# A change to a kernel

A Trainium2 kernel in Tile. Each change is traced through the code before it is run; then its result is given, and at the end why.

## The inputs

From the reference program:

~~~python
kernel_name = 'mk_xattn_ffn_d1_seqx_r8_18c863'
~~~

The reference program's inputs, by name, type and shape:

~~~text
x: float32 [8, 128, 512]
ctx_4096: float32 [8, 128, 512]
mask_1x1xSxS2_bk0: bool [1, 1, 128, 128]
L0_xattn_Wq: float32 [512, 4096]
L0_xattn_Wk: float32 [512, 1024]
L0_xattn_Wv: float32 [512, 1024]
L0_xattn_Wo: float32 [4096, 512]
L0_ffn_w1: float32 [1376, 512]
L0_ffn_w2: float32 [1376, 512]
L0_ffn_w3: float32 [512, 1376]
~~~

## The kernel

This version passes the check below.

~~~python
import math
from contextlib import ExitStack
import numpy as np
import concourse.bass as bass
import concourse.tile as tile
from concourse import mybir
from concourse.masks import make_identity
from concourse._compat import with_exitstack
F32 = mybir.dt.float32
F32R = mybir.dt.float32r
BF16 = mybir.dt.bfloat16
I32 = mybir.dt.int32
U8 = mybir.dt.uint8
AF = mybir.ActivationFunctionType
ALU = mybir.AluOpType
AX = mybir.AxisListType
P = 128
B, T, D = 8, 128, 512
NH, NKV, HD = 32, 8, 128
G = NH // NKV
H = 1376
KT = D // P
NHT = (H + P - 1) // P
EPS = 1e-5
ATTN_MULT = 0.08838834764831845
CAP = 30.0
BLK = 64
NF4 = np.array(
    [-1.0, -0.6961928009986877, -0.5250730514526367, -0.39491748809814453,
     -0.28444138169288635, -0.18477343022823334, -0.09105003625154495, 0.0,
     0.07958029955625534, 0.16093020141124725, 0.24611230194568634,
     0.33791524171829224, 0.44070982933044434, 0.5626170039176941,
     0.7229568362236023, 1.0], dtype=np.float32)
BOUNDS = (NF4[:-1] + NF4[1:]) * np.float32(0.5)
BIG = 2.0 ** 100
NEG = [i for i in range(15) if NF4[i] < 0]
POS = [i for i in range(15) if NF4[i + 1] > 0]
def tables():
    e = np.arange(0, HD, 2, dtype=np.float32)
    inv = (np.float32(1.0) / np.float32(10000.0) ** (e / np.float32(HD))).astype(np.float32)
    phase = np.arange(T, dtype=np.float32)[:, None] * inv[None, :]
    phase = np.tile(phase, (1, 2)).T
    cos, sin = np.cos(phase).astype(np.float32), np.sin(phase).astype(np.float32)
    sgn = sin.copy()
    sgn[:HD // 2] *= -1
    bias = np.array([np.nextafter(BOUNDS[i], np.float32(np.inf)) if i in NEG else -BOUNDS[i]
                     for i in range(15)] + [0], dtype=np.float32) * np.float32(BIG)
    return (np.ascontiguousarray(np.stack([cos, sgn])),
            np.ascontiguousarray(np.broadcast_to(bias, (P, 16))))
@with_exitstack
def block_kernel(ctx: ExitStack, tc: tile.TileContext, x, ctxt, mask, wq, wk, wv, wo, w1, w2, w3,
                 rope_tab, nf_bias, out):
    nc = tc.nc
    V, S, Q, E = nc.vector, nc.scalar, nc.gpsimd, nc.tensor
    cp = ctx.enter_context(tc.tile_pool(name="const", bufs=1))
    dram = ctx.enter_context(tc.tile_pool(name="dram", bufs=1, space=bass.MemoryType.DRAM))
    ps = ctx.enter_context(tc.tile_pool(name="ps", bufs=2, space=bass.MemoryType.PSUM))
    tp = ctx.enter_context(tc.tile_pool(name="tp", bufs=2))
    nf = ctx.enter_context(tc.tile_pool(name="nf", bufs=2))
    xp = ctx.enter_context(tc.tile_pool(name="xp", bufs=2))
    ctx.enter_context(tc.manual_schedule())
    def bank(tag, name):
        shape = [P, 1024 if tag == "pv" else 512]
        return ps.tile(shape, F32, tag=tag, name=name, bufs=2 if tag == "q" else 1)[:, :512]
    w12t_d = dram.tile([NHT, 2, P, 2, KT, P], F32, name="w12t_d")
    kr_d = dram.tile([NKV, 2, P, 512], F32, name="kr_d")
    v_d = dram.tile([NKV, P, B, HD], F32, name="v_d")
    dq3_d = dram.tile([P, 4 * H], F32, name="dq3_d")
    ident = cp.tile([P, P], F32, name="ident")
    make_identity(nc, ident)
    warm = bank("pv", "warm")
    for k in range(16):
        E.transpose(warm[:, k % 4 * P:(k % 4 + 1) * P], ident, ident)
    tab = cp.tile([P, 2, T], F32, name="tab")
    bias = cp.tile([P, 16], F32, name="bias")
    acc = [cp.tile([P, D], F32, name=f"acc{b}") for b in range(B)]
    def rsqrt(v, y, n, name):
        i = tp.tile([P, n], I32, tag="rs_i", name=f"i_{name}")
        t = tp.tile([P, n], F32, tag="rs_t", name=f"t_{name}")
        V.tensor_single_scalar(i, v.bitcast(I32), 1, op=ALU.logical_shift_right)
        V.tensor_scalar(y.bitcast(I32), i, -1.0, float(0x5F3759DF), ALU.mult, ALU.add)
        for _ in range(4):
            V.tensor_tensor(t, y, y, ALU.mult)
            V.scalar_tensor_tensor(t, t, -0.5, v, ALU.mult, ALU.mult)
            V.scalar_tensor_tensor(y, t, 1.5, y, ALU.add, ALU.mult)
    class LayerNorm:
        def __init__(self, bs, name):
            self.bs, self.name = list(bs), name
            self.mv = tp.tile([P, len(self.bs), 2], F32, tag="ln_mv", name=f"mv_{name}")
        def sums(self, b):
            st = tp.tile([P, 6], F32, tag="ln_st", name=f"st_{self.name}_{b}")
            V.bn_stats(st, acc[b])
            V.bn_aggr(self.mv[:, self.bs.index(b)], st)
        def finish(self):
            n = len(self.bs)
            self.y = tp.tile([P, n], F32, tag="ln_y", name=f"y_{self.name}")
            v = tp.tile([P, n], F32, tag="ln_v", name=f"v_{self.name}")
            V.tensor_single_scalar(v, self.mv[:, :, 1], EPS, op=ALU.add)
            rsqrt(v, self.y, n, self.name)
        def rows(self, b, tag="xn"):
            i = self.bs.index(b)
            xn = tp.tile([P, D], F32, tag=tag, name=f"xn_{self.name}_{b}")
            V.tensor_scalar(xn, acc[b], self.mv[:, i, 0:1], self.y[:, i:i + 1], ALU.subtract, ALU.mult)
            return xn
    def split(hi, lo, src, engine):
        S.copy(hi, src)
        engine.tensor_tensor(lo, src, hi, ALU.subtract)
    def transposed(hi, lo, src, name, tag):
        pt = bank(tag, f"pt_{name}")
        for k in range(KT):
            E.transpose(pt[:, k * P:(k + 1) * P], src[:, k * P:(k + 1) * P], ident)
        return lambda: split(hi, lo, pt.rearrange("p (k t) -> p k t", k=KT), V)
    def product(out, pairs):
        n = len(pairs)
        for i, ((ah, al), (bh, bl)) in enumerate(pairs):
            E.matmul(out, ah, bl, start=i == 0, stop=False)
            E.matmul(out, ah, bh, start=False, stop=False)
            E.matmul(out, al, bh, start=False, stop=i == n - 1)
    class Unit:
        def __init__(self, i):
            self.i, self.h, self.u = i, i if i < NHT else None, i - NHT
            self.n = 1024 if i < NHT else min(1024, 4 * H - self.u * 1024)
            self.nb = self.n // BLK
        def load(self):
            w = self.w = nf.tile([P, 1024], F32, tag="nf_w", name=f"w_{self.i}")[:, :self.n]
            if self.h is None:
                lo = self.u * 1024
                nc.sync.dma_start(w, w3.rearrange("(p e) h -> p (e h)", e=4)[:, lo:lo + self.n])
                return
            rows = slice(self.h * P, min(H, self.h * P + P))
            n = rows.stop - rows.start
            if n < P:
                Q.memset(w, 0.0)
            for j, src in enumerate((w1, w2)):
                nc.sync.dma_start(w[:n, j * D:(j + 1) * D], src[rows])
        def blocks(self, ap):
            return ap.rearrange("p (b k) -> p b k", k=BLK)
        def each(self, ap):
            return ap.unsqueeze(2).to_broadcast([P, self.nb, BLK])
        def scale(self):
            self.a = nf.tile([P, 16], F32, tag="nf_a", name=f"na_{self.i}")[:, :self.nb]
            r = self.r = nf.tile([P, 16], F32, tag="nf_r", name=f"nr_{self.i}")[:, :self.nb]
            V.tensor_reduce(self.a, self.blocks(self.w), AX.X, ALU.max, apply_absolute_value=True)
            V.tensor_single_scalar(r, self.a, 2.0 ** -126, op=ALU.max)
            V.reciprocal(r, r)
        def normalize(self):
            w = self.blocks(self.w)
            Q.tensor_tensor(w, w, self.each(self.r), ALU.mult)
        def bound(self, i):
            m = nf.tile([P, 1024], BF16, tag="nf_m", name=f"nm_{self.i}_{i}", bufs=3)[:, :self.n]
            up = i in POS
            S.activation(m, self.w, AF.Relu, bias=bias[:, i:i + 1], scale=BIG if up else -BIG)
            step = float(NF4[i + 1] - NF4[i])
            if i == NEG[-1]:
                self.c = ps.tile([P, 1024], F32, tag="c", name=f"nc_{self.i}", bufs=1)[:, :self.n]
                V.tensor_single_scalar(self.c, m, step, op=ALU.min)
            else:
                V.scalar_tensor_tensor(self.c, m, step, self.c, ALU.min,
                                       ALU.subtract if i == POS[0] else ALU.add)
        def finish(self):
            V.tensor_tensor(self.blocks(self.w), self.blocks(self.c), self.each(self.a), ALU.mult)
            if self.h is None:
                lo = self.u * 1024
                nc.sync.dma_start(dq3_d[:, lo:lo + self.n], self.w)
            else:
                to_store.extend(lambda tag, j=j: self.store(j, tag) for j in range(2))
        def store(self, j, tag):
            t = nf.tile([P, 2, KT, P], F32R, tag="nf_t", name=f"dqt_{self.h}_{j}")
            ready = transposed(t[:, 0], t[:, 1], self.w[:, j * D:(j + 1) * D], f"h{self.h}_{j}", tag)
            def later():
                ready()
                nc.sync.dma_start(w12t_d[self.h, j], t.bitcast(F32))
            stored.append(later)
    to_store, stored = [], []
    units = [Unit(i) for i in range(NHT + 6)]
    def quantize():
        for i, u in enumerate(units):
            for k, b in enumerate(NEG[::-1] + POS):
                u.bound(b)
                if i + 1 < len(units):
                    if k == 9 and i > 0:
                        units[i + 1].load()
                    if k == 12:
                        units[i + 1].scale()
                    if k == 13:
                        units[i + 1].normalize()
                if k == 14:
                    u.finish()
                yield
    stream = quantize()
    def pump(n):
        for _ in range(n):
            next(stream, None)
    def store(tag):
        if to_store:
            to_store.pop(0)(tag)
    def end_store():
        if stored:
            stored.pop()()
    def wide(name, pool=xp):
        return pool.tile([P, 2, KT, 512], F32R, tag="wide", name=name)
    wp = ctx.enter_context(tc.tile_pool(name="wp", bufs=2))
    a1 = ctx.enter_context(tc.tile_pool(name="a1", bufs=1))
    with ExitStack() as c1:
        xT = [wide(f"xT_{i}") for i in range(2)]
        cosq = a1.tile([P, T], F32, name="cosq")
        sgnq = a1.tile([P, T], F32, name="sgnq")
        mt = a1.tile([P, T], F32, name="mt")
        qr = {}
        raw_pool = []
        early = list(acc)
        def stage(src, shape, name):
            if early:
                raw = early.pop(0)
            else:
                raw = raw_pool[-1].tile([P, 512], F32, tag="raw", name=f"raw_{name}", bufs=3 if len(raw_pool) > 1 else 4)
            if len(shape) == 3:
                raw = raw.rearrange("p (k n) -> p k n", k=shape[1])
            nc.sync.dma_start(raw, src)
            return raw
        def columns(w, h, name):
            raw = stage(w[h], [P, KT, HD], name)
            t = wp.tile([P, 2, KT, HD], F32R, tag="wq", name=name, bufs=6)
            return t, lambda: split(t[:, 0], t[:, 1], raw, V if name == "wk_0" else Q)
        def rope(dst, src, cos, sgn, name, c=None):
            hd = HD // 2
            every = lambda ap: ap.unsqueeze(1).to_broadcast([P, 4, T])
            src4 = src.rearrange("p (b t) -> p b t", t=T)
            c = src4 if c is None else c
            s = tp.tile([P, 4, T], F32, tag="t2", name=f"rs_{name}")
            S.copy(s[:hd], src4[hd:])
            S.copy(s[hd:], src4[:hd])
            V.tensor_tensor(c, src4, every(cos), ALU.mult)
            Q.tensor_tensor(s, s, every(sgn), ALU.mult)
            return lambda: V.tensor_tensor(dst, c, s, ALU.add)
        wqt, todo = {}, {}
        def load_q(kv, g):
            wqt[kv, g], todo["q", kv, g] = columns(wq, kv * G + g, f"wq_{kv}_{g}")
        def q_proj(u, g):
            kv, half = divmod(u, 2)
            if g == 0:
                qr[u] = a1.tile([P, 4, G, T], F32, tag="qr", name=f"qr_{u}", bufs=2)
            pq = bank("q", f"pq_{u}_{g}")
            w, t = wqt[kv, g], xT[half]
            product(pq, [((w[:, 0, k], w[:, 1, k]), (t[:, 0, k], t[:, 1, k])) for k in range(KT)])
            return lambda: rope(qr[u][:, :, g, :], pq, cosq, sgnq, f"q{u}_{g}")
        with ExitStack() as c3:
            kv1 = c3.enter_context(tc.tile_pool(name="kv1", bufs=2))
            raw_pool.append(kv1)
            cT = [kv1.tile([P, KT, B * T], F32R, name=f"cT_{i}", bufs=1) for i in range(2)]
            wkt, wvt = {}, {}
            def load_c(half, k):
                cols = slice(half * 512, half * 512 + 512)
                raw = stage(ctxt[k * P:(k + 1) * P, cols], [P, 512], f"c_{half}_{k}")
                return lambda: split(cT[0][:, k, cols], cT[1][:, k, cols], raw, V)
            def load_v(j, k):
                raw = stage(wv[k * P:(k + 1) * P, j * 512:(j + 1) * 512], [P, 512], f"wv_{j}_{k}")
                if (j, k // 2) not in wvt:
                    wvt[j, k // 2] = kv1.tile([P, 2, 2, 512], F32R, tag="wv", name=f"wv_{j}_{k}", bufs=3)
                t = wvt[j, k // 2]
                return lambda: split(t[:, 0, k % 2], t[:, 1, k % 2], raw, (V, Q)[j])
            def load_k(kv, _):
                wkt[kv], later = columns(wk, kv, f"wk_{kv}")
                return later
            def load_first_q(g, _):
                load_q(0, g)
                return todo["q", 0, g]
            def k_proj(kv, half):
                cols = slice(half * 512, half * 512 + 512)
                pk = bank("q", f"pk_{kv}_{half}")
                w = wkt[kv]
                product(pk, [((w[:, 0, k], w[:, 1, k]), (cT[0][:, k, cols], cT[1][:, k, cols])) for k in range(KT)])
                def later():
                    kr = kv1.tile([P, 512], F32, tag="kr", name=f"kr_{kv}_{half}")
                    c = kv1.tile([P, 4, T], F32, tag="c", name=f"rc_k{kv}_{half}")
                    add = rope(kr.rearrange("p (b t) -> p b t", t=T), pk, tab[:, 0], tab[:, 1], f"k{kv}_{half}", c)
                    def last():
                        add()
                        nc.sync.dma_start(kr_d[kv, half], kr)
                    return last
                return later
            def v_proj(j, b):
                own = slice(b * T, b * T + T)
                pv = bank(("pv", "wo")[b % 2], f"pvp_{j}_{b}")
                product(pv, [((cT[0][:, k, own], cT[1][:, k, own]),
                              (wvt[j, k // 2][:, 0, k % 2], wvt[j, k // 2][:, 1, k % 2])) for k in range(KT)])
                def later():
                    v = kv1.tile([P, 4, HD], F32, tag="v", name=f"v_{j}_{b}")
                    S.copy(v, pv.rearrange("p (a d) -> p a d", a=4))
                    return lambda: nc.sync.dma_start(
                        v_d[4 * j:4 * j + 4, :, b, :].rearrange("a p d -> p a d"), v)
                return later
            mk8 = a1.tile([P, T], U8, name="mk8")
            def masks():
                mf = tp.tile([P, P], F32, tag="xn", name="mf")
                V.tensor_copy(mf, mk8)
                ones = tp.tile([P, P], F32, tag="xn", name="ones")
                Q.memset(ones, 1.0)
                pm = bank("s", "pm")
                E.transpose(pm[:, :T], mf, ident)
                V.tensor_copy(mt, pm[:, :T])
                pa = bank("s", "pa")
                E.matmul(pa[:, :T], ones, mt, start=True, stop=True)
                some = tp.tile([P, T], F32, tag="t_some", name="some", bufs=1)
                V.tensor_single_scalar(some, pa[:, :T], 1.0, op=ALU.min)
                V.tensor_tensor(cosq, tab[:, 0], some, ALU.mult)
                V.tensor_tensor(sgnq, tab[:, 1], some, ALU.mult)
                V.tensor_scalar(some, some, -1.0, 1.0, ALU.mult, ALU.add)
                V.tensor_tensor(mt, mt, some, ALU.max)
            def normal(b):
                own = slice(b % 4 * T, b % 4 * T + T)
                return transposed(xT[b // 4][:, 0, :, own], xT[b // 4][:, 1, :, own], xn.pop(b), f"x{b}", "s")
            def first():
                units[0].scale()
                units[0].normalize()
            tiles = [("k", 0, 0), ("k", 1, 0), ("k", 2, 0), ("k", 0, 1), ("k", 1, 1), ("k", 2, 1),
                     ("v", 0, 0), ("v", 0, 1), ("k", 3, 0), ("v", 0, 2), ("k", 3, 1), ("v", 0, 3),
                     ("k", 4, 0), ("v", 0, 4), ("k", 4, 1), ("v", 0, 5), ("k", 5, 0), ("v", 0, 6),
                     ("k", 5, 1), ("v", 0, 7), ("k", 6, 0), ("k", 6, 1), ("k", 7, 0), ("v", 1, 0),
                     ("v", 1, 1), ("k", 7, 1)] + [("v", 1, b) for b in range(2, B)] + [("q", 0, g) for g in range(G)]
            make = {"k": k_proj, "v": v_proj, "q": q_proj}
            plan = [[] for _ in range(len(tiles) + 1)]
            def load_tab(*_):
                nc.sync.dma_start(tab, rope_tab.rearrange("c d t -> d c t"))
                return lambda: None
            load = {"t": load_tab, "k": load_k, "c": load_c, "v": load_v, "q": load_first_q}
            loads = [(-1, "k", 0, 0)] + [(-1, "c", 0, k) for k in range(KT)]
            loads += [(-1, "t", 0, 0), (-1, "k", 1, 0), (0, "k", 2, 0), (0, "c", 1, 0), (0, "c", 1, 1), (1, "c", 1, 2), (1, "c", 1, 3)]
            loads += [(2, "v", 0, 0), (2, "v", 0, 1), (3, "v", 0, 2), (3, "v", 0, 3), (5, "k", 3, 0), (9, "k", 4, 0)]
            loads += [(12, "k", 5, 0), (15, "k", 6, 0), (17, "v", 1, 0), (18, "v", 1, 1), (19, "k", 7, 0)]
            loads += [(20, "v", 1, 2), (21, "v", 1, 3)] + [(24 + 2 * g, "q", g, 0) for g in range(G)]
            ready = []
            def advance(n):
                while True:
                    while loads and (early or len(ready) < 4) and loads[0][0] < n + 7:
                        when, what, i, j = loads.pop(0)
                        ready.append((when, load[what](i, j)))
                    if not ready or ready[0][0] > n:
                        return
                    ready.pop(0)[1]()
            plan[2] += [lambda: nc.sync.dma_start(bias, nf_bias), units[0].load]
            plan[3] += [lambda: nc.sync.dma_start(mk8, mask)]
            plan[5] += [units[1].load]
            for b in range(B):
                plan[2 + b].append(lambda b=b: nc.sync.dma_start(acc[b], x[b]))
            ln = LayerNorm(range(B), "x")
            xn, turned = {}, {}
            advance(-1)
            for b in range(B):
                plan[10 + b].append(lambda b=b: ln.sums(b))
                plan[18 + 2 * b].append(lambda b=b: xn.update({b: ln.rows(b)}))
                plan[19 + 2 * b].append(lambda b=b: turned.update({b: normal(b)}))
                plan[20 + 2 * b].append(lambda b=b: turned[b]())
            plan[6].append(first)
            plan[8].append(masks)
            plan[17].append(ln.finish)
            evac, last = None, None
            for n, (what, i, j) in enumerate(tiles):
                done = evac() if evac else None
                evac = make[what](i, j)
                if last:
                    last()
                last = done
                advance(n)
                end_store()
                for f in plan[n]:
                    f()
                if n % 2 == 0 and n >= 20:
                    store("s")
                if n >= 8 and n != 17:
                    pump(1)
            last()
            evac()()
            for f in plan[len(tiles)]:
                f()
        at = c1.enter_context(tc.tile_pool(name="at", bufs=2))
        raw_pool.append(at)
        wot, krt, vt, em, aT, ad = {}, {}, {}, {}, {}, {}
        def load_o(kv, g):
            h = kv * G + g
            raw = stage(wo[h * HD:(h + 1) * HD], [P, D], f"wo_{kv}_{g}")
            t = wot[kv, g] = at.tile([P, 2, D], F32R, tag="wo", name=f"wo_{kv}_{g}", bufs=8)
            todo["o", kv, g] = lambda: split(t[:, 0], t[:, 1], raw, Q if kv else V)
        def load_kv(kv):
            for half in range(2):
                krt[kv, half] = at.tile([P, 512], F32, tag="kr", name=f"krt_{kv}_{half}", bufs=4)
                nc.sync.dma_start(krt[kv, half], kr_d[kv, half])
            vt[kv] = at.tile([P, B, HD + 1], F32, tag="v", name=f"vt_{kv}")
            nc.sync.dma_start(vt[kv][:, :, :HD], v_d[kv])
            Q.memset(vt[kv][:, :, HD:], 1.0)
        def where(i):
            u, bb = divmod(i, 4)
            return u, u // 2, (u % 2) * 4 + bb, bb
        def scores(i):
            u, kv, b, bb = where(i)
            pl = bank("s", f"pl_{i}")
            E.matmul(pl, krt[kv, u % 2][:, bb * T:(bb + 1) * T], qr[u][:, bb].rearrange("p g t -> p (g t)"),
                     start=True, stop=True)
            th = at.tile([P, 512], F32, tag="th", name=f"th_{i}", bufs=3)
            S.activation(th, pl, AF.Tanh, scale=ATTN_MULT / CAP)
            S.activation(th, th, AF.Exp, scale=CAP)
            em[i] = th.rearrange("p (g t) -> p g t", g=G)
            Q.tensor_tensor(em[i], em[i], mt.unsqueeze(1).to_broadcast([P, G, T]), ALU.mult)
        def values(i):
            u, kv, b, bb = where(i)
            ad[i] = at.tile([P, G, HD], F32, tag="ad", name=f"ad_{i}")
            pv = ps.tile([P, G, 256], F32, tag="pv", name=f"pv_{i}", bufs=1)
            for g in range(G):
                E.matmul(pv[:, g, :HD + 1], em[i][:, g], vt[kv][:, b], start=True, stop=True)
            rs = tp.tile([P, G], F32, tag="rs", name=f"rs_{i}")
            V.reciprocal(rs.unsqueeze(2), pv[:, :, HD:HD + 1])
            V.tensor_tensor(ad[i], pv[:, :, :HD], rs.unsqueeze(2).to_broadcast([P, G, HD]), ALU.mult)
        def turn(i):
            aT[i] = at.tile([P, 2, G, T], F32R, tag="aT", name=f"aT_{i}")
            transposed(aT[i][:, 0], aT[i][:, 1], ad[i].rearrange("p g d -> p (g d)"), f"a{i}", "q")()
        def project(i):
            u, kv, b, bb = where(i)
            po = bank("wo", f"po_{i}")
            product(po, [((aT[i][:, 0, g], aT[i][:, 1, g]), (wot[kv, g][:, 0], wot[kv, g][:, 1]))
                         for g in range(G)])
            V.tensor_tensor(acc[b], acc[b], po, ALU.add)
        load_kv(0)
        early.append(tp.tile([P, 512], F32, tag="xn", name="raw_wo_0"))
        for g in range(G):
            load_o(0, g)
        end_store()
        N = 2 * NKV * 4
        xT2 = {}
        def normal2(b, xn, tag):
            if b % 4 == 0:
                xT2[b // 4] = wide(f"xT2_{b // 4}")
            t = xT2[b // 4]
            own = slice(b % 4 * T, b % 4 * T + T)
            return transposed(t[:, 0, :, own], t[:, 1, :, own], xn, f"y{b}", tag)
        w12, hT = {}, {}
        def load_w12(h):
            w12[h] = [wp.tile([P, 2, KT, P], F32R, tag="wq", name=f"w12_{h}_{j}", bufs=6) for j in range(2)]
            for j in range(2):
                nc.gpsimd.dma_start(w12[h][j], w12t_d[h, j])
        def gate_up(half, h, pool=None, between=None):
            t = xT2[half]
            pg, pu = bank("q", f"pg_{half}_{h}"), bank(("pv", "wo")[(half + h) % 2], f"pu_{half}_{h}")
            def one(w, p):
                product(p, [((w[:, 0, k], w[:, 1, k]), (t[:, 0, k], t[:, 1, k])) for k in range(KT)])
            one(w12[h][0], pg)
            if between:
                between()
            one(w12[h][1], pu)
            if h % 4 == 0:
                shape, name = [P, min(4, NHT - h), 512], f"hT_{half}_{h}"
                if h == 0:
                    hT[half, 0] = a1.tile(shape, F32, tag="qr", name=name, bufs=2)
                else:
                    hT[half, h // 4] = pool.tile(shape, F32, tag="hT", name=name, bufs=4)
            def later():
                sg = tp.tile([P, 512], F32, tag="t1", name=f"sg_{half}_{h}")
                S.activation(sg, pg, AF.Silu)
                V.tensor_tensor(hT[half, h // 4][:, h % 4], sg, pu, ALU.mult)
            return later
        due = {0: [("o", 0, 0)], 1: [("o", 0, 1), ("o", 0, 2), ("o", 0, 3)]}
        for i in range(N):
            u, kv, b, bb = where(i)
            s8 = i % 8
            if kv + 1 < NKV:
                if s8 == 0:
                    load_kv(kv + 1)
                if s8 < 4:
                    load_q(kv + 1, s8)
                else:
                    load_o(kv + 1, s8 - 4)
                due.setdefault(i + (2 if i < 4 else 1), []).append(("q" if s8 < 4 else "o", kv + 1, s8 % 4))
            if 0 <= i - 3:
                project(i - 3)
            if i == 59:
                ln = LayerNorm(range(4), "y0")
            if 59 <= i < 63:
                ln.sums(i - 59)
            store("s")
            if 0 <= i - 2 and i > 2:
                turn(i - 2)
            end_store()
            if i < 63:
                pump(1)
            turned = [q_proj(u + 1, g)() for g in ({0: (0, 1), 1: (2,), 2: (3,), 3: ()}.get(i, (bb,)))
                      if u + 1 < 2 * NKV]
            if i == 2:
                turn(0)
            if 0 <= i - 1:
                values(i - 1)
            scores(i)
            for f in turned:
                f()
            pump(2 if 1 < i < 58 else 1 if i < 62 else 0)
            if i == 62:
                ln.finish()
                xn = {k: ln.rows(k, ("xn", "t2")[k // 2]) for k in range(4)}
            if i == 63:
                for k in range(4):
                    normal2(k, xn[k], "q")()
            for k in due.pop(i, ()):
                todo[k]()
            if i == 61:
                for h in range(3):
                    load_w12(h)
        project(N - 3)
        turn(N - 2)
        values(N - 1)
        ln = LayerNorm((4, 5), "y1")
        ln.sums(4)
        ln.sums(5)
        project(N - 2)
        turn(N - 1)
        ln.finish()
        xn = {k: ln.rows(k) for k in (4, 5)}
        ln = LayerNorm((6, 7), "y2")
        ln.sums(6)
        evac = gate_up(0, 0, between=lambda: project(N - 1))
        ln.sums(7)
        ln.finish()
        xn.update({k: ln.rows(k, "t2") for k in (6, 7)})
        turned = [normal2(k, xn[k], ("s", "wo")[k % 2]) for k in (4, 5)]
        evac()
        for f in turned:
            f()
        evac = gate_up(0, 1)
    f1 = ctx.enter_context(tc.tile_pool(name="f1", bufs=2))
    w3t, d3, hs, turned = {}, {}, {}, {}
    def load_w3(h):
        n = min(P, H - h * P)
        d3[h] = f1.tile([P, 4, P], F32, tag="o", name=f"d3_{h}", bufs=4)[:, :, :n]
        nc.sync.dma_start(d3[h], dq3_d.rearrange("p (e h) -> p e h", e=4)[:, :, h * P:h * P + n])
    def turn_w3(h):
        n = min(P, H - h * P)
        pool, tag, bufs = (f1, "w3t", 8) if h < 8 else (nf, "nf_t", 2) if h < 10 else (nf, "nf_w", 2)
        t = w3t[h] = pool.tile([P, 2, KT, P], F32R, tag=tag, name=f"w3t_{h}", bufs=bufs)
        if h % 3 == 0:
            turned[0] = ps.tile([P, 1024], F32, tag="c", name=f"pt3_{h}", bufs=1)
        pt = bank("s", f"pt3_{h}") if h % 3 == 2 else turned[0][:, h % 3 * 512:h % 3 * 512 + 512]
        for e in range(4):
            E.transpose(pt[:n, e * P:(e + 1) * P], d3[h][:, e], ident)
        own = t.rearrange("p i k c -> p i (k c)")[:n].rearrange("p i (c e) -> p i c e", e=4)
        split(own[:, 0], own[:, 1], pt[:n].rearrange("p (e c) -> p c e", e=4), V)
    def split_h(b, i):
        n = min(4, NHT - 4 * i)
        t = hs[b, i] = wp.tile([P, 2, KT, P], F32R, tag="wq", name=f"hs_{b}_{i}", bufs=6)
        split(t[:, 0, :n], t[:, 1, :n], hT[b // 4, i][:, :, b % 4 * T:b % 4 * T + T], V)
    order = [(0, 2), (1, 0), (1, 1), (1, 2)] + [(half, h) for h in range(3, NHT) for half in range(2)]
    down = [(b, i) for b in range(B) for i in range(3)]
    last = len(order) - 1
    w3_at = {last - 3: (0, 1, 2), last - 2: (3, 4, 5), last - 1: (6, 7, 8), last: (9, 10)}
    for n, (half, h) in enumerate(order):
        evac()
        evac = gate_up(half, h, f1)
        if n == 0:
            for f in [normal2(k, xn[k], ("s", "wo")[k % 2]) for k in (6, 7)]:
                f()
        if half == 1 and h + 3 < NHT:
            load_w12(h + 3)
        pump(0 if n < 1 else 4 if n % 4 == 1 else 3 if n < last - 4 else 10 ** 6)
        if n == last:
            for b, i in down[:3]:
                split_h(b, i)
        for k in w3_at.get(n, ()):
            turn_w3(k)
        for k in w3_at.get(n + 1, ()):
            load_w3(k)
    evac()
    for n, (b, i) in enumerate(down):
        if n + 3 < len(down):
            split_h(*down[n + 3])
        if i == 0:
            pairs = []
        for h in range(4 * i, min(NHT, 4 * i + 4)):
            m = min(P, H - h * P)
            t, s = w3t[h].rearrange("p i k c -> p i (k c)"), hs[b, i]
            pairs.append(((s[:m, 0, h % 4], s[:m, 1, h % 4]), (t[:m, 0], t[:m, 1])))
        if i == 2:
            o = f1.tile([P, D], F32, tag="o", name=f"o_{b}", bufs=4)
            parts = 2 if b == B - 1 else 1
            for j in range(parts):
                own = slice(j * D // parts, (j + 1) * D // parts)
                pd = bank("q", f"pd_{b}_{j}")
                product(pd[:, own], [(s, (th[:, own], tl[:, own])) for s, (th, tl) in pairs])
                V.tensor_tensor(o[:, own], acc[b][:, own], pd[:, own], ALU.add)
                nc.sync.dma_start(out[b][:, own], o[:, own])
_INS = ["x", "ctx_4096", "mask_1x1xSxS2_bk0", "L0_xattn_Wq", "L0_xattn_Wk", "L0_xattn_Wv",
        "L0_xattn_Wo", "L0_ffn_w1", "L0_ffn_w2", "L0_ffn_w3"]
def laid_out(name, a):
    if a.dtype == np.bool_:
        return a.reshape(a.shape[-2:])
    if name == "ctx_4096":
        return np.ascontiguousarray(a.reshape(B * T, D).T)
    if name in ("L0_xattn_Wq", "L0_xattn_Wk"):
        return np.ascontiguousarray(a.reshape(KT, P, -1, HD).transpose(2, 1, 0, 3))
    return a
def kernel(**inputs):
    import concourse.bacc as bacc
    from concourse.bass_utils import run_bass_kernel_spmd
    nc = bacc.Bacc("TRN2", target_bir_lowering=False, num_devices=1)
    arrays, args = {}, []
    for name in _INS:
        arrays[f"in_{name}"] = laid_out(name, np.ascontiguousarray(inputs[name]))
    arrays["in_rope"], arrays["in_bias"] = tables()
    for name, a in arrays.items():
        args.append(nc.dram_tensor(name, a.shape, mybir.dt.from_np(a.dtype), kind="ExternalInput").ap())
    args.append(nc.dram_tensor("out", (B, T, D), F32, kind="ExternalOutput").ap())
    with tile.TileContext(nc) as tc:
        block_kernel(tc, *args)
    r = run_bass_kernel_spmd(nc, [arrays], core_ids=[0])
    return r.results[0]["out"]
~~~

## The check

Each version is built for the chip and then run in the instruction-level simulator with its race detector on. The run must end, and the outputs must be finite and agree with the reference within bounds. A version can fail by a data race, a semaphore race, a deadlock, NaN or inf, wrong values, a read of memory that it has not written, or a refusal by the build. The simulator fills memory that was never written with NaN and refuses most reads of bytes that still belong to an earlier tile. Tile gives a tile its slot at its first write; tiles of one tag take their slots in the order in which the code first writes them, while other ready work may be reordered; a deadlock over slots is found when the kernel is built.

## Change 1, to the kernel above

~~~diff
--- before.py
+++ after.py
@@ -163,7 +163,7 @@
                 lo = self.u * 1024
                 nc.sync.dma_start(dq3_d[:, lo:lo + self.n], self.w)
             else:
-                to_store.extend(lambda tag, j=j: self.store(j, tag) for j in range(2))
+                fresh.extend(lambda tag, j=j: self.store(j, tag) for j in range(2))
         def store(self, j, tag):
             t = nf.tile([P, 2, KT, P], F32R, tag="nf_t", name=f"dqt_{self.h}_{j}")
             ready = transposed(t[:, 0], t[:, 1], self.w[:, j * D:(j + 1) * D], f"h{self.h}_{j}", tag)
@@ -171,7 +171,7 @@
                 ready()
                 nc.sync.dma_start(w12t_d[self.h, j], t.bitcast(F32))
             stored.append(later)
-    to_store, stored = [], []
+    fresh, to_store, stored = [], [], []
     units = [Unit(i) for i in range(NHT + 6)]
     def quantize():
         for i, u in enumerate(units):
@@ -194,6 +194,8 @@
     def store(tag):
         if to_store:
             to_store.pop(0)(tag)
+        to_store.extend(fresh)
+        fresh.clear()
     def end_store():
         if stored:
             stored.pop()()
@@ -243,7 +245,10 @@
             pq = bank("q", f"pq_{u}_{g}")
             w, t = wqt[kv, g], xT[half]
             product(pq, [((w[:, 0, k], w[:, 1, k]), (t[:, 0, k], t[:, 1, k])) for k in range(KT)])
-            return lambda: rope(qr[u][:, :, g, :], pq, cosq, sgnq, f"q{u}_{g}")
+            def later():
+                c = None if u > 1 else raw_pool[-1].tile([P, 4, T], F32, tag="c", name=f"rc_q{u}_{g}")
+                return rope(qr[u][:, :, g, :], pq, cosq, sgnq, f"q{u}_{g}", c)
+            return later
         with ExitStack() as c3:
             kv1 = c3.enter_context(tc.tile_pool(name="kv1", bufs=2))
             raw_pool.append(kv1)
@@ -432,14 +437,15 @@
             t = xT2[b // 4]
             own = slice(b % 4 * T, b % 4 * T + T)
             return transposed(t[:, 0, :, own], t[:, 1, :, own], xn, f"y{b}", tag)
-        w12, hT = {}, {}
+        w12, hT, ups = {}, {}, []
         def load_w12(h):
             w12[h] = [wp.tile([P, 2, KT, P], F32R, tag="wq", name=f"w12_{h}_{j}", bufs=6) for j in range(2)]
             for j in range(2):
                 nc.gpsimd.dma_start(w12[h][j], w12t_d[h, j])
         def gate_up(half, h, pool=None, between=None):
             t = xT2[half]
-            pg, pu = bank("q", f"pg_{half}_{h}"), bank(("pv", "wo")[(half + h) % 2], f"pu_{half}_{h}")
+            pg, pu = bank("q", f"pg_{half}_{h}"), bank(("pv", "wo")[len(ups) % 2], f"pu_{half}_{h}")
+            ups.append(h)
             def one(w, p):
                 product(p, [((w[:, 0, k], w[:, 1, k]), (t[:, 0, k], t[:, 1, k])) for k in range(KT)])
             one(w12[h][0], pg)
@@ -518,7 +524,7 @@
         ln.sums(7)
         ln.finish()
         xn.update({k: ln.rows(k, "t2") for k in (6, 7)})
-        turned = [normal2(k, xn[k], ("s", "wo")[k % 2]) for k in (4, 5)]
+        turned = [normal2(k, xn[k], ("s", "q")[k % 2]) for k in (4, 5)]
         evac()
         for f in turned:
             f()
@@ -552,7 +558,7 @@
         evac()
         evac = gate_up(half, h, f1)
         if n == 0:
-            for f in [normal2(k, xn[k], ("s", "wo")[k % 2]) for k in (6, 7)]:
+            for f in [normal2(k, xn[k], ("s", "q")[k % 2]) for k in (6, 7)]:
                 f()
         if half == 1 and h + 3 < NHT:
             load_w12(h + 3)
~~~

### Trace

1. Hunks in order.
- `Unit.finish`: the two store lambdas go to `fresh` instead of `to_store`.
- `fresh` is a new list.
- `store(tag)` pops from `to_store`, then moves `fresh` into it. Touched: reads of `nf_w` (2 slots), PSUM tag "s", `nf_t`.
- `q_proj`: for u of 0 or 1, a `c` tile [P,4,T] F32 under tag "c" of `raw_pool[-1]`; otherwise None.
- `gate_up`: `pu` alternates "pv"/"wo" by call count, through a new list `ups`.
- `normal2` for batches 5 and 7: tag "q" (2 slots) instead of "wo".

2. Does the later store still read `self.w` before its slot is rewritten? `w_{i+2}` takes the slot of `w_i`. Its write is `units[i + 1].load()` under `k == 9 and i > 0`, which is the tenth pump after unit i's `u.finish()`. Both transposes of `w_i` must be emitted before that pump, or the load would wait on reads that stand behind it.

3. First trip, projection loop. The tile list has 6+6+6+6+2 entries, then 6 v and 4 q, so n runs 0..35. Pumps come at n = 8..35 except 17. Unit 0's fifteenth pump is at n = 23 (nine for 8..16, six for 18..23). `store("s")` runs at even n from 20, before that n's pump. At n = 24 it only moves `fresh`; at 26 it emits j=0; at 28 it emits j=1. Unit 1's k=9 is at n = 33. Five tiles remain, and `units[2].load()` follows both reads.

4. Transition. Unit 1 has k=0..11 at n = 24..35. Attention i=0 pumps 1+1 (k=12,13); at i=1 the first pump is k=14, which finishes unit 1, and the second is unit 2 k=0. The store at i=2 moves the pair, then k=1,2,3. Store j=0 comes at i=3, then k=4,5,6. Store j=1 comes at i=4, before k=7. The load at k=9 is the third pump of i=4, so j=1 precedes it by program position.

5. Middle trip, worst phase: a finish on the first pump of iteration i leaves 2 pumps there, 3 in i+1 and 3 in i+2, so 8 pumps before the j=1 store at i+3. The load is the tenth. Other phases leave 7 or 6. The margin is small, but it never closes.

6. Last trip. NHT = 11, so unit 10 finishes at step 165. Steps total 27 before attention, 31 after i=1, and 163 after i=45, so step 165 is the second pump of i=46. The stores land at i=48 and i=49. Unit 12's load is step 175, the last pump of i=49, after that iteration's store. All `w12t_d` writes are emitted by i=49, well before `load_w12(h)` at i=61. Nothing is stranded in `fresh`, since `store("s")` runs through i=63.

7. Could the moved stores overlap another user of bank "s"? In the projection loop `normal(b)` writes "s" on odd n (19+2b) and `turned[b]()` evacuates it on the next even n before `store("s")`. The stored bank is read by `end_store()` at the following n, ahead of that n's plan. Parity is unchanged: n = 26 and 28 in place of 24 and 26. In attention, `store("s")` and `end_store()` both precede `scores(i)`. A unit takes about five iterations and its stores finish within three, so `to_store` does not pile up and `stored` holds one entry.

8. The `c` tile. For u=0 the calls are tiles n = 32..35; `later` is run by `evac()`, the last by `evac()()`, all inside `with ExitStack() as c3`. So `raw_pool[-1]` is `kv1`, whose tag "c" has the same [P,4,T] F32 shape with 2 slots. Each tile's last read is the add in `rope`'s returned lambda, called one tile later, as for k tiles.

9. For u=1 the calls are at i = 0, 1, 2 and `raw_pool[-1]` is `at`. At i=0 the list `(0, 1)` makes two c tiles live at once, and 2 slots hold them; `for f in turned: f()` releases them. i=1 and i=2 need one each. Batch u=2 begins at i=4 with None. The write `V.tensor_tensor(c, src4, every(cos), ALU.mult)` has one PSUM input and one SBUF input, which is legal; it fills all of c before the add reads it. The scratch `s` on tag "t2" also has two slots, as before. Writing c to SBUF removes the PSUM write into `pq`, and `pq` gets free earlier.

10. Does `at` still fit? Per partition outside it:
- const: 512+1024+64+16384 = 17984.
- tp: 384 (six small tags) +128+3·4096+512 = 13312.
- nf: 8192+128+128+6144+8192 = 22784.
- xp 32768; wp 24576; a1: 3·512+16384+128 = 18048.
- Sum: 129472.

`kv1`: 32768+8192+24576+4096+4096+4096 = 77824, a peak of 207296. `at` before: 6144+32768+8192+8256+6144+4096+8192 = 73792; with c (4096) 77888, a peak of 207360. The Trainium skill's SBUF page gives about 208 KiB usable, which leaves about 5,500 bytes. The new peak exceeds the old one by only 64 bytes.

11. `gate_up` banks. Calls go (0,0) pv, (0,1) wo, (0,2) pv, (1,0) wo, and alternate after that. Every call is preceded by `evac()` of the previous one except the first, so at most one `pu` is unread. In the first call `between` runs `project(N - 1)` on "wo" while `pu_0_0` is on "pv": no shared bank. `values(N - 1)` used "pv" earlier and its V reads are already emitted. `pu_0_1` on "wo" follows po's read `V.tensor_tensor(acc[b], acc[b], po, ALU.add)`.

12. `normal2` on "q": can a slot be missing? After gate_up(0,0), `pg_0_0` holds one slot of two, unread until `evac()`. `turn(N - 1)` evacuated its q bank at once by the trailing `()`. So `pt_y5` takes the other slot, then `evac()` and `f()` free both before `pg_0_1`. At n = 0, `evac()` frees `pg_0_1`, gate_up(0,2) takes one slot, and `pt_y7` the other; `f()` reads it immediately. PE never waits for a read that is emitted behind it. Batches 4 and 6 keep "s", which no pending tile holds. xT2_1 is complete before gate_up(1,0) at n = 1.

13. Forecast. No place found fails. The riskiest new access is the delayed transpose of `self.w` against the two-slot `nf_w` reload; `if k == 9 and i > 0:` closes it, with at most 8 pumps before the second store and the reload on the tenth. The arithmetic of rope and the products is unchanged. The version should pass.

Verdict before the run: it passes the check (chance of passing: 92 in 100).

### Result

The version passed the check.

## Why change 1 passed

A near version deadlocked:

~~~text
DeadlockException: Deadlock detected!
Tile rc_q1_1_1275 (needed by I-1279, InstTensorTensor from kernel.py::235) is waiting for a slot of tag 'c' of pool 'at' (bufs=1); all of that tag's slots are held by rc_q1_0_1256.
Tile rs_q1_2_1316 (needed by I-1317, InstTensorCopy from kernel.py::233) is waiting for a slot of tag 't2' of pool 'tp' (bufs=2); all of that tag's slots are held by rs_q1_0_1257, rs_q1_1_1276.
Tile pq_1_3_1353 (needed by I-1354, InstMatmult from kernel.py::116) is waiting for a slot of tag 'q' of pool 'ps' (bufs=2); all of that tag's slots are held by pq_1_1_1262, pq_1_2_1302.
[cut]
~~~

From that version to this one:

~~~diff
--- before.py
+++ after.py
@@ -247,5 +247,5 @@
             product(pq, [((w[:, 0, k], w[:, 1, k]), (t[:, 0, k], t[:, 1, k])) for k in range(KT)])
             def later():
-                c = None if u > 1 else raw_pool[-1].tile([P, 4, T], F32, tag="c", name=f"rc_q{u}_{g}", bufs=2 - u)
+                c = None if u > 1 else raw_pool[-1].tile([P, 4, T], F32, tag="c", name=f"rc_q{u}_{g}")
                 return rope(qr[u][:, :, g, :], pq, cosq, sgnq, f"q{u}_{g}", c)
             return later
~~~

The place that could most easily have broken is the new tag "c" tile for u = 1. At i = 0, `{0: (0, 1), ...}` makes `turned` call `q_proj(1, 0)()` and then `q_proj(1, 1)()`. Each call runs `rope`, which writes a c tile in pool `at` and only returns the add that reads it. Those adds come later, at `for f in turned: f()`, after `scores(i)`. Two c tiles are therefore live together. `raw_pool[-1].tile([P, 4, T], F32, tag="c", name=f"rc_q{u}_{g}")` inherits `bufs=2` from `at`, so both fit.

The near version had `bufs=2 - u`, one slot at u = 1. Its message says `rc_q1_1_1275` waits for tag 'c' while `rc_q1_0_1256` holds the only slot. The holder's release needs its add, which the code writes after the multiply that is waiting (`kernel.py::235`). The waits for 't2' and 'q' are likely downstream.

The deciding rule, read from the code order and the message: where `manual_schedule` fixes the order of an engine that both writes a tag's tiles and makes their last reads, the tag needs a slot for each tile that this engine writes before it has emitted the last read of any of them. The unchanged kernel avoided this because `c = src4 if c is None else c` reused the tile's own PSUM bank of the two-slot tag "q".

On a chip. No chip run of this version is shown, and a pass in the simulator leaves that open.

The trace in hindsight. The forecast was right. Step 9 decided it: "two c tiles live at once, and 2 slots hold them". That is exactly the count the near version got wrong. Recounting confirms step 5's 8 pumps before the j=1 store against a reload on the tenth, step 6's finish at step 165 and load at 175, and step 10's sums of 207296 and 207360 with about 5,500 bytes left. Step 13 named the `nf_w` reload as the riskiest access, while the near version broke at the c tile. The pass settles, for the build and simulator, the doubts about space, delayed stores and the moved PSUM tags.

To carry over. When a change gives a deferred-evacuation helper its own pool tile, count how many of its tiles are written before the first deferred read is emitted, for each caller's batch, and compare that with the tag's `bufs` in the pool used there.
